# A change to a kernel

A Trainium2 kernel in raw Bass. Each change is traced through the code before it is run; then its result is given, and at the end why.

## The inputs

From the reference program:

~~~python
kernel_name = 'mk_gnn_resnorm_d4_gnn_r32_a93b61'
~~~

The reference program's inputs, by name, type and shape:

~~~text
x: float32 [3125, 256]
src: int32 [50000]
dst: int32 [50000]
edge_attr_50: float32 [50000, 50]
edge_type_2: int32 [50000]
edge_weight: float32 [50000]
L1_gnn_query: float32 [64, 256]
L1_gnn_gate_w1: float32 [512, 256]
L1_gnn_gate_b1: float32 [256]
L1_gnn_gate_w2: float32 [256, 256]
L1_gnn_gate_b2: float32 [256]
L1_gnn_W1: float32 [2, 768, 512]
L1_gnn_q1: float32 [512, 4]
L1_gnn_k1: float32 [512, 4]
L1_gnn_b1: float32 [512]
L1_gnn_W2: float32 [2, 512, 512]
L1_gnn_q2: float32 [512, 4]
L1_gnn_k2: float32 [512, 4]
L1_gnn_b2: float32 [512]
L1_gnn_W3: float32 [2, 512, 128]
L1_gnn_q3: float32 [128, 1]
L1_gnn_k3: float32 [128, 1]
L1_gnn_b3: float32 [128]
L1_gnn_proj_w: float32 [128, 256]
L1_gnn_proj_b: float32 [256]
L2_gnn_aw_W: float32 [256, 256]
L2_gnn_aw_b: float32 [256]
L2_gnn_m1_W: float32 [50, 256]
L2_gnn_m1_b: float32 [256]
L2_gnn_m2_W: float32 [256, 256]
L2_gnn_m2_b: float32 [256]
L2_gnn_o1_W: float32 [256, 256]
L2_gnn_o1_b: float32 [256]
L2_gnn_o2_W: float32 [256, 256]
L2_gnn_o2_b: float32 [256]
L3_gnn_W: float32 [256, 256]
L3_gnn_b: float32 [256]
~~~

## The kernel

This version passes the check below. Parts that the changes do not touch are left out, as marked.

~~~python
from contextlib import ExitStack
import numpy as np
import concourse.bass as bass
from concourse import mybir
F32 = mybir.dt.float32
I32 = mybir.dt.int32
ALU = mybir.AluOpType
ACT = mybir.ActivationFunctionType
AX = mybir.AxisListType
N, E, D = 3125, 50000, 256
P = 125
NT, ET = N // P, E // P
EC = 100
NEC = ET // EC
K = 64
R = 2 * K
# ... lines 17 to 21 left out
NCOL = (STAGES + 2) * G
LV = 6
U = 16
HF = 4
Q4 = U // HF
STEPS = ET + NT - 1
KS = -(-STEPS // U) * U
NODE_SHIFT = 0.5 / P - 0.5
T = 12
NS = KS // T
# ... lines 32 to 37 left out
def host_constants():
# ... lines 39 to 48 left out
    part, heads = np.arange(H4), np.zeros((H4, 8 + T), np.float32)
# ... lines 50 to 54 left out
class Mem:
# ... lines 56 to 64 left out
    def sb(self, name, shape, dt=F32):
        return self.ctx.enter_context(self.nc.sbuf_tensor(f"{self.phase}_{name}_sb", shape, dt))
    def ps(self, name, shape=(128, 512)):
        return self.ctx.enter_context(self.nc.psum_tensor(f"{self.phase}_{name}_ps", list(shape), F32))
    def sem(self, name):
        self.sems.append(self.nc.alloc_semaphore(f"{self.phase}_{name}"))
        return self.sems[-1]
EP, EF = 125, 400
SUBS = 4
WIN = 8
NF = 4
BATCH, NBATCH = 25, 5
SPLIT = 13
def layer0_list(nc, mem, dr, col, turns):
# ... lines 79 to 82 left out
    sn, cs, one = (mem.sb(n, [EP, EF]) for n in ("sn", "cs", "one"))
# ... lines 84 to 87 left out
    offset, total, first = mem.sb("offset", [EP, 1]), mem.sb("total", [EP, 1]), mem.sb("first", [EP, 1])
# ... lines 89 to 105 left out
     packed, added, rho_made, rho_turned, rho_copied, stored) = (mem.sem(n) for n in (
         "landed", "angles", "sines", "ranked", "counted", "wins", "win_made", "plane_made", "turned", "copied",
         "dve_picked", "packed", "added", "rho_made", "rho_turned", "rho_copied", "stored"))
    vec = nc.vector
# ... lines 110 to 115 left out
    with nc.Block() as block:
# ... lines 117 to 126 left out
        def _(dve):
# ... lines 128 to 233 left out
            def gather(b):
                for h in range(2):
# ... lines 236 to 238 left out
                    _, starts = nc.values_load_multi_w_load_instructions(
                        window[0:1, first_row:first_row + n], engines=(mybir.EngineType.DVE,), min_val=0,
                        max_val=(NCOL - WIN) * NF)
                    flat = acc[:].rearrange("k c f -> k (c f)")
                    for r in range(n):
                        here = flat[:, bass.ds(starts[r], WIN * NF)]
# ... lines 245 to 319 left out
def layer0_turn(nc, mem, dr, col, turns, mt):
# ... lines 321 to 344 left out
    vec = nc.vector
# ... lines 346 to 350 left out
    with nc.Block() as block:
        @block.sync
        def _(sp):
# ... lines 354 to 357 left out
            def load(group, q):
                rows = dr["rho"].rearrange("c r -> (c r)")[bass.ds(group * (G * R), G * R)]
                sp.dma_start(rb[q][:].rearrange("p g r -> p (g r)"), rows.partition_broadcast(128)).then_inc(
                    (sems["rb_in0"], sems["rb_in1"])[q], 16)
# ... lines 362 to 575 left out
    k["part"] = mem.sb("k_part", [1, NS, T // HF], I32)
    k["etile"] = mem.sb("k_etile", [1, KS + U], I32)
# ... lines 578 to 584 left out
    k["first"] = mem.sb("k_first", [EC, NEC], I32)
# ... lines 586 to 588 left out
def edge_order(nc, mem, dr, keep):
# ... lines 590 to 600 left out
    cut, one = mem.sb("cut", shape), mem.sb("one", shape)
# ... lines 602 to 617 left out
    landed, floats, counted, placed = (mem.sem("o_" + n) for n in ("landed", "floats", "counted", "placed"))
    stored, back, turned, copied = (mem.sem("o_" + n) for n in ("stored", "back", "turned", "copied"))
    member, summed, taken, cosine = (mem.sem("o_" + n) for n in ("member", "summed", "taken", "cosine"))
    local, ends_made, dl_turned, dl_copied, masked, mask_out = (mem.sem("o_" + n) for n in (
        "local", "ends_made", "dl_turned", "dl_copied", "masked", "mask_out"))
    vec = nc.vector
    def tiles(name):
        return dr[name].rearrange("(c p l) -> p c l", p=EC, l=P)
    with nc.Block() as block:
# ... lines 627 to 649 left out
        def _(pool):
            pool.wait_ge(found, 1)
            for t in range(NT):
                nc.gpsimd.indirect_dma_start(
                    out=near_i[:, t, :], out_offset=None, in_=dr["dst"].rearrange("(e l) -> e l", l=P),
                    in_offset=bass.IndirectOffsetOnAxis(ap=tile_i[:, t:t + 1], axis=0)).then_inc(near_in, 16)
        @block.vector
        def _(dve):
# ... lines 658 to 663 left out
            vec.memset(keep["etile"][:], 0)
# ... lines 665 to 669 left out
            vec.tensor_copy(keep["first"][:], f["dst"][:, :, 0])
# ... lines 671 to 753 left out
                    vec.tensor_tensor(keep["part"][:], apart[:], ends_of[:, :, :, 0], ALU.max)
# ... lines 755 to 763 left out
                    vec.tensor_copy(keep["etile"][0:1, 0:KS], ps[0:1, :]).then_inc(taken, 1)
# ... lines 765 to 808 left out
            for n in range(-(-NS // 4)):
                dve.wait_ge(dl_turned, n + 1)
                count = min(4, NS - 4 * n)
# ... lines 812 to 838 left out
        def _(pe):
# ... lines 840 to 848 left out
            for n, src in enumerate((gapb, one, d1, row, f["src"], cut, eid)):
# ... lines 850 to 853 left out
                last.then_inc(summed, 1)
# ... lines 855 to 877 left out
def source_order(nc, mem, dr, keep, gate):
    src, tile, lane = mem.sb("src", [P, ET]), mem.sb("tile", [P, ET]), mem.sb("lane", [P, ET])
    hot, running = mem.sb("hot", [P, NT, ET]), mem.sb("running", [P, NT, ET])
    before, count, base = mem.sb("before", [P, NT]), mem.sb("count", [P, NT]), mem.sb("base", [P, NT])
    place, step = mem.sb("place", [P, ET]), mem.sb("step", [P, ET])
# ... lines 883 to 887 left out
    landed, blanked, cleared, counted, totals, spread, started, passed, listed = (mem.sem(n) for n in (
        "landed", "blanked", "cleared", "counted", "totals", "spread", "begun", "passed", "listed"))
# ... lines 890 to 892 left out
    vec, mm, pr = nc.vector, nc.tensor.matmul, gate["pr"]
    LOADS = PROJECTION_LOADS + 5
    with nc.Block() as block:
# ... lines 896 to 912 left out
        def _(pe):
            pe.wait_ge(landed, 32)
            pe.wait_ge(counted, 1)
            mm(ps_total[0:NT, 0:1], count[:], ones[:, 0:1], start=True, stop=True).then_inc(totals, 1)
# ... lines 917 to 1020 left out
def group_edges(nc, pool, dr, keep, tiles, sem):
    for t in tiles:
        nc.gpsimd.indirect_dma_start(
            out=dr["grouped"], out_offset=bass.IndirectOffsetOnAxis(ap=keep["place"][:, t:t + 1], axis=0),
            in_=keep["value"][:, t, :], in_offset=None).then_inc(sem, 16)
def put_queries(nc, qe, keep, t, qsb, sem):
    nc.gpsimd.indirect_dma_start(
        out=qe, out_offset=bass.IndirectOffsetOnAxis(ap=keep["q_row"][:, t:t + 1], axis=0),
        in_=qsb[:, t].rearrange("p r h -> p (r h)"), in_offset=None).then_inc(sem, 16)
def node_tiles(nc, keep, first, count):
    _, tiles = nc.values_load_multi_w_load_instructions(keep["nk"][0:1, bass.ds(first, count)], engines=(mybir.EngineType.DVE,),
                                                        min_val=0, max_val=NT - 1)
    return tiles
def part_tiles(nc, keep, s, engine):
    parts = T // HF
    _, values = nc.values_load_multi_w_load_instructions(
        keep["part"][:].rearrange("o s p -> o (s p)")[:, bass.ds(s * parts, parts)], engines=(engine,), min_val=0, max_val=NT)
    return values
def attention(nc, mem, dr, keep, agg, heads, width, layer):
    H, W = heads, width // heads
    F, HT, PART = H * (W + 1), heads * T, P * 2 * heads
# ... lines 1042 to 1046 left out
    gx = mem.sb("gx", [P, 3, T, F + H])
    qs = mem.sb("qs", [P, KS, H])
    first = mem.sb("first", [EC, NEC, 2, H])
# ... lines 1050 to 1055 left out
    sel = mem.sb("sel", [P, 1, T // HF, HF, P])
# ... lines 1057 to 1059 left out
    hot = mem.sb("hot", [H4, 8 + T])
# ... lines 1061 to 1074 left out
    (landed, held, first_in, edge_in, spread, q_summed, q_taken, blank, cleared) = (nm(n) for n in (
        "landed", "held", "first_in", "edge_in", "spread", "q_summed", "q_taken", "blank", "cleared"))
    cut_made, cut_out = nm("cut_made"), [nm(f"cut_out{p}") for p in range(T // HF)]
    x_in, m_in = [nm(f"x{q}") for q in range(3)], [nm(f"m{q}") for q in range(3)]
    (scored, score_turned, ends_made, ends_listed, carried, carry_turned, ready, exped, grown_made, weights_turned,
     weights_made, mask_used, parted, acted, summed, added) = (nm(n) for n in (
         "scored", "score_turned", "ends_made", "ends_listed", "carried", "carry_turned", "ready", "exped", "grown_made",
         "weights_turned", "weights_made", "mask_used", "parted", "acted", "summed", "added"))
    vec, mm = nc.vector, nc.tensor.matmul
    PARTS = T // HF
    with nc.Block() as block:
        @block.gpsimd
        def _(pool):
            for c in range(NEC):
                nc.gpsimd.indirect_dma_start(
                    out=first[:, c].rearrange("p r h -> p (r h)"), out_offset=None, in_=q_table,
                    in_offset=bass.IndirectOffsetOnAxis(ap=keep["first"][:, c:c + 1], axis=0)).then_inc(first_in, 16)
            for step in range(STEPS):
                q, j = step // T % 3, step % T
                if step >= 3 * T and step % HF == 0:
                    pool.wait_ge(summed, step - 2 * T + HF)
                nc.gpsimd.indirect_dma_start(
                    out=gx[:, q, j, :], out_offset=None, in_=table, in_offset=bass.IndirectOffsetOnAxis(
                        ap=keep["row_step"][:, step:step + 1], axis=0)).then_inc(x_in[q], 16)
        @block.sync
        def _(sp):
# ... lines 1101 to 1105 left out
            sp.dma_start(hot[:], dr["c_heads"]).then_inc(landed, 16)
# ... lines 1107 to 1111 left out
            def store_cuts(s):
                for p in range(PARTS):
                    sp.wait_ge(cut_made, s * PARTS + p + 1)
                    sp.dma_start(dr["hots"][:, bass.ds((s * T + p * HF) * P, HF * P)], cuts[:, p].rearrange("p j n -> p (j n)")).then_inc(
# ... lines 1116 to 1131 left out
        def _(act):
            def weights(s):
                act.wait_ge(ready, s + 1)
                nc.scalar.activation(wexp[:], dw[:], ACT.Exp).then_inc(exped, 1)
            def scale(s, q):
                act.wait_ge(weights_made, s + 1)
                for j in range(T):
                    for h in range(H - 1 if j < shared * HF else H):
                        here = gx[:, q, j, h * (W + 1):(h + 1) * (W + 1)]
# ... lines 1141 to 1158 left out
        def _(pe):
# ... lines 1160 to 1185 left out
            def sums(s, q, p, together):
                n = s * T + p * HF
                for j in range(HF):
                    if together:
                        b, flags = p, dict(start=(j == 0), stop=(j == HF - 1))
                        if j == 0:
                            pe.wait_ge(added, n + 1)
                    else:
                        b, flags = (p + j) % 3, dict(start=True, stop=True)
                        pe.wait_ge(added, n + (1 if j < 2 else HF + j - 1))
                    pe.wait_ge(acted, n + j + 1)
                    for half in range(banks):
                        at = p * HF + j
                        last = mm(psa[b][0:P, half, 0:BF], sel[:, 0, p, j, :], gx[:, q, at, half * BF:(half + 1) * BF],
                                  **flags)
                    last.then_inc(summed, 1)
                if not together:
                    pe.wait_ge(added, n + 2 * HF + 1)
            pe.nop().then_inc(summed, T)
# ... lines 1205 to 1242 left out
        def _(dve):
# ... lines 1244 to 1267 left out
            for n in range(HF + 1):
                dve.nop().then_inc(added, 1)
            dve.wait_ge(q_taken, H)
            def score(s, q, landings):
                missing = KS - STEPS if isinstance(s, int) and s == NS - 1 else 0
                dve.wait_ge(x_in[q], landings * (16 * T) - 16 * missing)
# ... lines 1274 to 1277 left out
            def spread_in_tiles(s, q, landings):
                dve.wait_ge(m_in[q], landings * 16)
# ... lines 1280 to 1284 left out
                vec.tensor_tensor(lhs[:], hot[0:HT, 0:H].unsqueeze(1).broadcast_to([HT, 2, H]),
                                  both[:, P - 1:P + 1].unsqueeze(2).broadcast_to([HT, 2, H]), ALU.mult).then_inc(ends_made, 1)
            def spread_over_tiles(s):
                here = bass.ds(s * T, T)
# ... lines 1289 to 1297 left out
                vec.tensor_tensor(wide[:], carry[:].unsqueeze(2).broadcast_to([H, 2, H, T]),
                                  ident[0:H, 0:H].unsqueeze(1).unsqueeze(3).broadcast_to([H, 2, H, T]), ALU.mult).then_inc(
                                      carried, 1)
            def shift(s, q):
# ... lines 1302 to 1310 left out
                dve.nop().then_inc(ready, 1)
# ... lines 1312 to 1321 left out
            def hot_nodes(s, p):
                dve.wait_ge(summed, s * T + p * HF + HF)
# ... lines 1324 to 1326 left out
            def last_head(s, q, p, loads=False):
                tiles = None
                if p < shared:
                    here = gx[:, q, p * HF:p * HF + HF, (H - 1) * (W + 1):F]
# ... lines 1331 to 1342 left out
            def add(n, b, tile, steps):
                dve.wait_ge(summed, n + steps + T)
                here = agg[:, bass.ds(tile, 1), 0:F].rearrange("p o (b f) -> p (o b) f", b=banks)
                vec.tensor_tensor(here, psa[b][0:P, :, 0:BF], here, ALU.add).then_inc(added, steps)
                dve.drain()
            def grow_and_add(n, tile, steps):
                dve.wait_ge(summed, n + steps + T)
                here = agg[:, bass.ds(tile, 1), 0:F].rearrange("p o f -> p (o f)")
# ... lines 1351 to 1354 left out
                last.then_inc(added, steps)
# ... lines 1356 to 1370 left out
            def block_of(s, i, q, ahead):
                nxt, later = (q + 1) % 3, (q + 2) % 3
# ... lines 1373 to 1415 left out
    vec = nc.vector
# ... lines 1417 to 1426 left out
    vec = nc.vector
# ... lines 1428 to 1458 left out
def table_row(pr, xsb, r):
    H, W = pr["heads"], pr["width"] // pr["heads"]
# ... lines 1461 to 1464 left out
def nodes_gate(nc, mem, dr, keep, mt, gate):
    LAST, GN, RING = len(GROUPS) - 1, 4, 3
# ... lines 1467 to 1485 left out
    vec, mm = nc.vector, nc.tensor.matmul
    HALVES = [(g, GROUPS[g][a:a + 2]) for g in range(LAST + 1) for a in range(0, len(GROUPS[g]), 2)]
# ... lines 1488 to 1492 left out
    with nc.Block() as block:
# ... lines 1494 to 1640 left out
        def _(act):
# ... lines 1642 to 1647 left out
            def hidden(g):
                n = len(GROUPS[g]) * P
                act.wait_ge(gh_made, g + 1)
                for o in range(2):
                    last = nc.scalar.activation(ght[:, o, 0:n], psg[:, o, 0:n], ACT.Relu, bias=gc[:, o:o + 1])
                last.then_inc(ght_made, 1)
# ... lines 1654 to 1674 left out
        def _(dve):
            def residual(k):
# ... lines 1677 to 1679 left out
                here = slice(some.start, some.stop)
                vec.tensor_tensor(xn[:, here], psy[0:P, 0:len(some), :], xn[:, here], ALU.add).then_inc(y_taken, 1)
# ... lines 1682 to 1740 left out
def nodes_attend(nc, mem, dr, keep, agg, bias, names, width, heads, first):
    F, H = width, heads
    FW, RING, RAW, AHEAD = F + H, 3, 4, 3
# ... lines 1744 to 1758 left out
    vec, mm = nc.vector, nc.tensor.matmul
    xw = (dr["xw"] if H == 4 else dr["xw1"]).rearrange("(r n) c -> n r c", r=2)
    SCATTERS, BEFORE = (3, 6 * NT) if first else (2, 9 * NT)
    with nc.Block() as block:
        @block.sync
        def _(sp):
            sp.dma_start(bb[:], dr[bias].partition_broadcast(P)).then_inc(bias_in, 16)
            sp.dma_start(ident[:], dr["c_ident"]).then_inc(ident_in, 16)
            def load_kept(t):
                if t >= RAW:
                    sp.wait_ge(kept_used, t - RAW + 1)
                sp.dma_start(kept[:, t % RAW, :], rows(dr["h1"], t)).then_inc(kept_in[t % RAW], 16)
# ... lines 1771 to 1833 left out
        def _(act):
            def take_turned(t):
# ... lines 1836 to 1838 left out
                nc.scalar.activation(ht[:, t % 2].rearrange("p b n -> p (b n)"), pst[t % 2][:, 0:4 * P],
                                     ACT.Relu if first else ACT.Copy).then_inc(ht_made, 1)
# ... lines 1841 to 1850 left out
            def keep_rows(t):
                if first:
                    act.wait_ge(raw_made, t + 1)
                    act.dma_start(rows(dr["h1"], t), raw[:, t % RAW, :]).then_inc(kept_out[t % RAW], 16)
            def fold_kept(t):
                if not first and t < NT:
# ... lines 1857 to 1869 left out
            if first:
# ... lines 1871 to 1873 left out
        def _(dve):
            def attend(t):
                here = agg[:, t, 0:4 * 129].rearrange("p (h c) -> p h c", c=129)
                if t >= RAW:
                    dve.wait_ge(turned, t - RAW + 1)
                    if first:
                        dve.wait_ge(kept_out[t % RAW], 16 * (t // RAW))
                for h in range(4):
                    last = vec.scalar_tensor_tensor(raw[:, t % RAW, 128 * h:128 * h + 128], here[:, h, 0:128], den[:, t, h:h + 1],
                                                    bb[:, 128 * h:128 * h + 128], ALU.mult, ALU.add)
                if first:
# ... lines 1885 to 1905 left out
            vec.tensor_scalar(den[:], agg[:, 0:NT, 0:4 * 129].rearrange("p t (h c) -> p t h c", c=129)[:, :, :, 128], 1e-16, None,
# ... lines 1907 to 1922 left out
def nodes_mix(nc, mem, dr, keep, agg):
    LAST, GN = len(GROUPS) - 1, 4
# ... lines 1925 to 1940 left out
    x_in, grouped = mem.sem("x_in"), mem.sem("grouped")
    h2_out = [mem.sem(f"h2_out{q}") for q in range(2)]
    vec, mm = nc.vector, nc.tensor.matmul
# ... lines 1944 to 1947 left out
    with nc.Block() as block:
        @block.sync
        def _(sp):
# ... lines 1951 to 1956 left out
            for g in range(LAST + 1):
                if g:
                    sp.wait_ge(x_in, 32 * g)
                sp.dma_start(xa[:, tiles(g)], by_node("x0", g)).then_inc(x_in, 16)
                sp.dma_start(xb[:, tiles(g)], by_node("x1", g)).then_inc(x_in, 16)
            for g in range(LAST + 1):
# ... lines 1963 to 1965 left out
                sp.dma_start(by_node("h2", g), hsb[:, g % 2, 0:len(GROUPS[g])]).then_inc(h2_out[g % 2], 16)
# ... lines 1967 to 1970 left out
        def _(pool):
            nc.gpsimd.memset(power[:], -0.5).then_inc(powered, 1)
            pool.wait_ge(powered, 1)
            def root(out, x, g, made, done):
                n = len(GROUPS[g])
                pool.wait_ge(made, g + 1)
# ... lines 1977 to 2063 left out
        def _(dve):
            vec.memset(idle[:], 1.0)
            vec.tensor_scalar(den[:], agg[:, 0:NT, 128], 1e-16, None, ALU.add)
# ... lines 2067 to 2071 left out
            def attend(g):
                if g >= 2:
                    dve.wait_ge(turned, g - 1)
                for j, t in enumerate(GROUPS[g]):
                    last = vec.scalar_tensor_tensor(raw[:, g % 2, j, :], agg[:, t, 0:128], den[:, t:t + 1], b3[:], ALU.mult,
                                                    ALU.add)
                last.then_inc(raw_made, 1)
            def outer_bias(g):
                dve.wait_ge(x_in, 32 * (g + 1))
                vec.tensor_tensor(xa[:, tiles(g)], xa[:, tiles(g)], pb[:].unsqueeze(1).broadcast_to([P, len(GROUPS[g]), D]), ALU.add)
            def take_table(g):
# ... lines 2083 to 2086 left out
                vec.tensor_tensor(hsb[:, g % 2, 0:n], psh[0:P, 0:n, :], ab[:].unsqueeze(1).broadcast_to([P, n, D]), ALU.add).then_inc(
# ... lines 2088 to 2104 left out
                    vec.bn_stats(stats[:, t, :], xb[:, t, :])
                dve.drain()
                for t in GROUPS[g]:
                    vec.bn_aggr(mv[:, t, :], stats[:, t, :])
                dve.drain()
                vec.tensor_scalar(var[:, tiles(g)], mv[:, tiles(g), 1], 1e-5, None, ALU.add).then_inc(var_made, 1)
            def scale(g):
                dve.wait_ge(rsd_made, g + 1)
                for t in GROUPS[g]:
                    last = vec.tensor_scalar(xa[:, t, :], xb[:, t, :], mv[:, t, 0:1], rsd[:, t:t + 1], ALU.subtract, ALU.mult)
                last.then_inc(x2_made, 1)
            attend(0)
            attend(1)
            outer_bias(0)
            dve.drain()
            for g in range(LAST + 2):
                if g <= LAST:
                    squares(g)
                if g:
                    scale(g - 1)
                if g <= LAST:
                    residual(g)
                if g + 1 < LAST:
                    attend(g + 2)
                if g < LAST:
                    outer_bias(g + 1)
# ... lines 2131 to 2229 stand in the diff
                for x, lg, _ in parts:
                    nc.scalar.activation(lg[:], x, ACT.Abs)
                act.drain()
                for x, lg, _ in parts:
                    nc.scalar.activation(lg[:], lg[:], ACT.Exp, scale=-1.0)
                act.drain()
                for x, lg, made in parts[::-1]:
# ... lines 2237 to 2305 stand in the diff
    stats, mv = mem.sb("stats", [P, NT, 6]), mem.sb("mv", [P, NT, 2])
    w1, w2, w3 = (mem.sb(n, [128, 2, D]) for n in ("w1", "w2", "w3"))
    b1, half = mem.sb("b1", [128, 2]), mem.sb("half", [128, 1])
    b2, b3 = mem.sb("b2", [P, D]), mem.sb("b3", [P, D])
    ident = mem.sb("ident", [128, 128])
    at, lg, f1, h1 = (mem.sb(n, [128, 2, GN * P]) for n in ("at", "lg", "f1", "h1"))
    x3t, hs = mem.sb("x3t", [128, 2, GN * P]), mem.sb("hs", [P, 2, GN, D + 1])
    xr = mem.sb("xr", [P, NT, D])
    psa, psf = mem.ps("a", [128, 2, 512]), mem.ps("f", [128, 2, 512])
    pso, psh = mem.ps("o", [128, GN, D]), mem.ps("h", [128, GN, D])
    (landed, powered, blank, turned, at_made, hid, log_made, f1_made, h1_made, o_made, o_taken, var_made, rsd_made, x3_made,
     x3_turned, x3t_made, table, h3_made, x3_out, x_in) = (mem.sem(n) for n in (
         "landed", "powered", "blank", "turned", "at_made", "hid", "log_made", "f1_made", "h1_made", "o_made", "o_taken",
         "var_made", "rsd_made", "x3_made", "x3_turned", "x3t_made", "table", "h3_made", "x3_out", "x_in"))
    grouped = mem.sem("grouped")
    h3_out = [mem.sem(f"h3_out{q}") for q in range(2)]
    vec, mm = nc.vector, nc.tensor.matmul
    def tiles(g):
        return slice(GROUPS[g].start, GROUPS[g].stop)
    def by_node(name, g):
        return dr[name].rearrange("(t p) c -> p t c", p=P)[:, tiles(g)]
    with nc.Block() as block:
        @block.sync
        def _(sp):
            with nc.allow_non_contiguous_dma(reason="a short vector"):
# ... lines 2331 to 2336 left out
            for g in range(LAST + 1):
                if g:
                    sp.wait_ge(x_in, 16 * g)
                sp.dma_start(xr[:, tiles(g)], by_node("x2", g)).then_inc(x_in, 16)
# ... lines 2341 to 2360 left out
        def _(pe):
            def turn(g):
# ... lines 2363 to 2366 left out
                for j, t in enumerate(GROUPS[g]):
                    for b in range(2):
                        last = nc.tensor.transpose(psa[:, b, j * P:j * P + P], agg[:, t, 128 * b:128 * b + 128], ident[0:P, 0:P])
                last.then_inc(turned, 1)
            def hidden(g):
                n = len(GROUPS[g]) * P
                pe.wait_ge(at_made, g + 1)
                if g:
                    pe.wait_ge(f1_made, g)
                for o in range(2):
                    for b in range(2):
                        last = mm(psf[:, o, 0:n], w1[:, b, 128 * o:128 * o + 128], at[:, b, 0:n], start=(b == 0), stop=(b == 1))
                last.then_inc(hid, 1)
            def outer(g):
                pe.wait_ge(h1_made, g + 1)
                if g:
                    pe.wait_ge(o_taken, g)
                for j in range(len(GROUPS[g])):
                    for b in range(2):
                        last = mm(pso[0:P, j, :], h1[:, b, j * P:j * P + P], w2[:, b, :], start=(b == 0), stop=(b == 1))
# ... lines 2387 to 2407 left out
            hidden(0)
            turn(1)
            for g in range(LAST + 2):
                if g < LAST:
                    hidden(g + 1)
# ... lines 2413 to 2420 left out
        def _(act):
# ... lines 2422 to 2424 left out
            def take_turned(g):
                n = len(GROUPS[g]) * P
                act.wait_ge(turned, g + 1)
                if g:
                    act.wait_ge(hid, g)
                nc.scalar.copy(at[:, :, 0:n], psa[:, :, 0:n]).then_inc(at_made, 1)
            def log(g):
                n = len(GROUPS[g]) * P
                act.wait_ge(f1_made, g + 1)
                nc.scalar.activation(lg[:, :, 0:n], f1[:, :, 0:n], ACT.Abs)
                act.drain()
                nc.scalar.activation(lg[:, :, 0:n], lg[:, :, 0:n], ACT.Exp, scale=-1.0)
                act.drain()
                nc.scalar.activation(lg[:, :, 0:n], lg[:, :, 0:n], ACT.Ln, scale=0.5, bias=half[:]).then_inc(log_made, 1)
# ... lines 2439 to 2445 left out
            log(0)
            take_turned(1)
            for g in range(LAST + 2):
                if g < LAST:
                    log(g + 1)
# ... lines 2451 to 2455 left out
        def _(dve):
# ... lines 2457 to 2461 left out
            def bias(g):
                n = len(GROUPS[g]) * P
                dve.wait_ge(hid, g + 1)
# ... lines 2465 to 2468 left out
            def soft(g):
# ... lines 2470 to 2473 left out
                vec.scalar_tensor_tensor(h1[:, :, 0:n], f1[:, :, 0:n], 0.0, lg[:, :, 0:n], ALU.max, ALU.add).then_inc(h1_made, 1)
                dve.drain()
            def residual(g):
                n = len(GROUPS[g])
                dve.wait_ge(o_made, g + 1)
                dve.wait_ge(x_in, 16 * (g + 1))
# ... lines 2480 to 2493 left out
            def outer_bias(g):
                dve.wait_ge(x_in, 16 * (g + 1))
                vec.tensor_tensor(xr[:, tiles(g)], xr[:, tiles(g)], b2[:].unsqueeze(1).broadcast_to([P, len(GROUPS[g]), D]), ALU.add)
            def take_table(g):
# ... lines 2498 to 2501 left out
                vec.tensor_tensor(hs[:, g % 2, 0:n, 0:D], psh[0:P, 0:n, :], b3[:].unsqueeze(1).broadcast_to([P, n, D]), ALU.add).then_inc(
# ... lines 2503 to 2517 left out
def source_mean(nc, mem, dr, keep, agg):
    W, RING = D + 1, 4
    HALVES = STEPS // HF
    TURNS, LEFT = divmod(HALVES, RING)
    gx = mem.sb("gx", [P, RING, HF, W])
    grouped = mem.sb("grouped", [P, KS, 2], I32)
    lane, sel = mem.sb("lane", [P, KS]), mem.sb("sel", [P, 2, HF, P])
# ... lines 2525 to 2529 left out
    listed, landed, x3_in, sel_made, summed, added, var_made, root_made, made, done = (mem.sem(n) for n in (
        "listed", "landed", "x3_in", "sel_made", "summed", "added", "var_made", "root_made", "made", "done"))
    x_in = [mem.sem(f"x{q}") for q in range(RING)]
    vec = nc.vector
# ... lines 2534 to 2536 left out
    with nc.Block() as block:
        @block.sync
        def _(sp):
# ... lines 2540 to 2543 left out
            for g in range(NT // GROUP):
                sp.wait_ge(made, g + 1)
# ... lines 2546 to 2549 left out
        def _(pool):
            pool.wait_ge(listed, 16)
            for step in range(STEPS):
                h, j = step // HF, step % HF
                if h >= RING and j == 0:
                    pool.wait_ge(summed, (h - RING + 2) * HF)
                nc.gpsimd.indirect_dma_start(
                    out=gx[:, h % RING, j, :], out_offset=None, in_=dr["h3"], in_offset=bass.IndirectOffsetOnAxis(
                        ap=grouped[:, step, 0:1], axis=0)).then_inc(x_in[h % RING], 16)
        @block.tensor
        def _(pe):
            pe.nop().then_inc(summed, HF)
            def sums(h, i, q):
                pe.wait_ge(sel_made, h + 1)
                pe.wait_ge(added, h + 1)
                pe.wait_ge(x_in[q], i * (16 * HF) + 16 * HF)
                for j in range(HF):
                    nc.tensor.matmul(pss[q % 2][0:P, j, 0:W], sel[:, q % 2, j, :], gx[:, q, j, :], start=True,
                                     stop=True).then_inc(summed, 1)
            with pe.Fori(0, TURNS) as i:
                for q in range(RING):
                    sums(i * RING + q, i, q)
            for q in range(LEFT):
                sums(TURNS * RING + q, TURNS, q)
# ... lines 2574 to 2578 left out
        def _(dve):
            def pick(h, q):
                vec.tensor_tensor(sel[:, q % 2], iota[0:P, 0:P].unsqueeze(1).broadcast_to([P, HF, P]),
                                  lane[:, bass.ds(h * HF, HF)].unsqueeze(2).broadcast_to([P, HF, P]),
                                  ALU.is_equal).then_inc(sel_made, 1)
            def add(h, q):
                _, tiles = nc.values_load_multi_w_load_instructions(
                    keep["bucket"][0:1, bass.ds(h * HF, HF)], engines=(mybir.EngineType.DVE,), min_val=0, max_val=NT - 1)
                for j in range(HF):
                    dve.wait_ge(summed, h * HF + (HF + j + 1))
                    here = agg[:, bass.ds(tiles[j], 1), 0:W].rearrange("p o f -> p (o f)")
                    vec.tensor_tensor(here, pss[q % 2][0:P, j, 0:W], here, ALU.add)
                    dve.drain()
                dve.nop().then_inc(added, 1)
            for t in range(0, NT + 1, 13):
                vec.memset(agg[:, t:t + 13, 0:W], 0.0)
            dve.nop().then_inc(added, 2)
# ... lines 2596 to 2601 left out
            with dve.Fori(0, TURNS - 1) as i:
# ... lines 2603 to 2605 left out
            for h in range((TURNS - 1) * RING, HALVES):
# ... lines 2607 to 2609 left out
            vec.tensor_scalar(inv[:], agg[:, 0:NT, D], 1.0, None, ALU.max)
# ... lines 2611 to 2614 left out
            for t in range(NT):
                vec.scalar_tensor_tensor(x3[:, t, :], agg[:, t, 0:D], inv[:, t:t + 1], x3[:, t, :], ALU.mult, ALU.add)
# ... lines 2617 to 2627 left out
            for t in range(NT):
                last = vec.tensor_scalar(res[:, t, :], x3[:, t, :], mv[:, t, 0:1], root[:, t:t + 1], ALU.subtract, ALU.mult)
                if t % GROUP == GROUP - 1:
                    last.then_inc(made, 1)
def build(nc, dr):
# ... lines 2633 to 2636 left out
        dr[name] = nc.dram_tensor("scratch_" + name, shape, F32, kind="Internal").ap()
    dr["hots"] = nc.dram_tensor("scratch_hots", (P, KS * P), F32, kind="Internal").ap()
    dr["grouped"] = nc.dram_tensor("scratch_grouped", (P * KS, 2), I32, kind="Internal").ap()
    def phase(name):
        return Mem(nc, name)
    with phase("keep") as keeper:
# ... lines 2643 to 2650 left out
        keep = edge_lists(keeper)
# ... lines 2652 to 2661 left out
        agg = keeper.sb("agg", [P, NT + 1, 516])
# ... lines 2663 to 2696 left out
    dr = {n: nc.dram_tensor("in_" + n, a.shape, mybir.dt.from_np(a.dtype), kind="ExternalInput").ap()
          for n, a in arrays.items()}
# ... lines 2699 to 2702 left out
~~~

## The check

Each version is built for the chip and then run in the instruction-level simulator with its race detector on. The run must end, and the outputs must be finite and agree with the reference within bounds. A version can fail by a data race, a semaphore race, a deadlock, NaN or inf, wrong values, a read of memory that it has not written, or a refusal by the build. The simulator fills memory that was never written with NaN and refuses most reads of bytes that still belong to an earlier tile. The race detector takes semaphore waits and drains, with what follows from them, as order. Queue order serves between TensorE's matmuls and transposes, except in the row-tile case below; on another engine it does not order a compute instruction's write after an earlier compute instruction's read, whatever the distance. It also counts as data races, when nothing orders them, two engines on one PSUM bank and 32-partition quadrant, reads included; two matmuls from different row tiles of one tiling mode into one bank and quadrant; and two Pool instructions in which different Q7 cores both read or both write the same 16 partitions, the cores being counted from each operand's start partition. A wait on an engine's compute instruction covers its earlier compute instructions. Most reads of SBUF or PSUM bytes last written under another tensor's name are refused, padding included.

## Change 1, to the kernel above

~~~diff
--- before.py
+++ after.py
@@ -2131,99 +2131,125 @@
                     dve.drain()
                 if g:
                     take_table(g - 1)
+def quad_tiles(nc, keep, first, count, engine):
+    _, values = nc.values_load_multi_w_load_instructions(
+        keep["part"][:].rearrange("o s p -> o (s p)")[:, bass.ds(first, count)], engines=(engine,), min_val=0, max_val=NT,
+        skip_runtime_bounds_check_because="parts are made on chip as tile numbers below NT, or NT")
+    return values
 def filter_sum(nc, mem, dr, keep, agg):
     C4 = HF * P
-    gx = mem.sb("gx", [P, 2, HF, D])
+    LAP = 4
+    QUADS = STEPS // HF
+    LOOPS = (QUADS - 6) // LAP
+    gx = mem.sb("gx", [P, LAP, HF, D])
     ea = mem.sb("ea", [64, 2, HF, P])
     m1, m2, mb = mem.sb("m1", [64, D]), mem.sb("m2", [128, 2, D]), mem.sb("mb", [P, D])
     half = mem.sb("half", [128, 1])
     lg1, h1 = ([mem.sb(f"{n}{q}", [128, 2, C4]) for q in range(2)] for n in ("lg1", "h1"))
-    f2, lg2 = ([mem.sb(f"{n}{q}", [P, HF, D]) for q in range(2)] for n in ("f2", "lg2"))
-    ms = mem.sb("ms", [P, HF, D])
+    f2, lg2, ms = ([mem.sb(f"{n}{q}", [P, HF, D]) for q in range(2)] for n in ("f2", "lg2", "ms"))
     sel = mem.sb("sel", [P, 2, HF, P])
     ps1, ps2, ps3 = [mem.ps(f"1{q}", [128, 2, 512]) for q in range(2)], mem.ps("2", [128, HF, D]), mem.ps("3", [128, HF, D])
-    (landed, used, ea_free, hid, log1_made, h1_made, filt, f2_made, log2_made, ms_made,
+    (landed, ea_free, hid, log1_made, h1_made, filt, f2_made, log2_made, ms_made,
      summed, added) = (mem.sem(n) for n in (
-         "landed", "used", "ea_free", "hid", "log1_made", "h1_made", "filt",
-         "f2_made", "log2_made", "ms_made", "summed", "added"))
-    x_in, e_in, hot_in = ([mem.sem(f"{n}{q}") for q in range(2)] for n in ("x", "e", "hot"))
+         "landed", "ea_free", "hid", "log1_made", "h1_made", "filt", "f2_made", "log2_made", "ms_made",
+         "summed", "added"))
+    x_in = [mem.sem(f"x{q}") for q in range(LAP)]
+    e_in, hot_in = ([mem.sem(f"{n}{q}") for q in range(2)] for n in ("e", "hot"))
     vec, mm = nc.vector, nc.tensor.matmul
-    TURNS, U2 = STEPS // (2 * HF), 2 * HF
+    def runs(i, r):
+        return not isinstance(i, int) or 0 <= LAP * i + r < QUADS
+    def later(i, r, first):
+        return not isinstance(i, int) or LAP * i + r >= first
+    def laps(engine, lap):
+        lap(-1, LAP)
+        with engine.Fori(0, LOOPS) as i:
+            lap(i, LAP)
+        for i in range(LOOPS, -(-QUADS // LAP)):
+            lap(i, min(LAP, QUADS - i * LAP))
     with nc.Block() as block:
         @block.gpsimd
         def _(pool):
-            pool.wait_ge(landed, 16 * 4)
             for step in range(STEPS):
-                j, q = step % HF, step // HF % 2
-                if j == 0:
-                    pool.wait_ge(used, step // HF + 1)
+                j, n = step % HF, step // HF
+                if j == 0 and n >= LAP:
+                    pool.wait_ge(ms_made, n - LAP + 1)
                 nc.gpsimd.indirect_dma_start(
-                    out=gx[:, q, j, :], out_offset=None, in_=dr["h2"], in_offset=bass.IndirectOffsetOnAxis(
-                        ap=keep["src_step"][:, step:step + 1], axis=0)).then_inc(x_in[q], 16)
+                    out=gx[:, n % LAP, j, :], out_offset=None, in_=dr["h2"], in_offset=bass.IndirectOffsetOnAxis(
+                        ap=keep["src_step"][:, step:step + 1], axis=0)).then_inc(x_in[n % LAP], 16)
         @block.sync
         def _(sp):
             sp.dma_start(m1[0:50, :], dr["L2_gnn_m1_W"]).then_inc(landed, 16)
             sp.dma_start(m1[50:51, :], dr["L2_gnn_m1_b"].rearrange("(o c) -> o c", o=1)).then_inc(landed, 16)
             sp.dma_start(m2[:], dr["L2_gnn_m2_W"].rearrange("(b p) o -> p b o", p=128)).then_inc(landed, 16)
             sp.dma_start(mb[:], dr["L2_gnn_m2_b"].partition_broadcast(P)).then_inc(landed, 16)
-            def load(first, q):
-                for j in range(HF):
-                    tile = sp.value_load(keep["etile"][0:1, bass.ds(first + j, 1)], min_val=0, max_val=ET - 1)
-                    sp.dma_start(ea[0:50, q, j, :], dr["ea_t"][:, bass.ds(tile * P, P)]).then_inc(e_in[q], 16)
-            def load_hots(n, q):
-                sp.dma_start(sel[:, q].rearrange("p j n -> p (j n)"), dr["hots"][:, bass.ds(n * (HF * P), HF * P)]).then_inc(
-                    hot_in[q], 16)
+            def load(i, r):
+                if runs(i, r):
+                    if later(i, r, 2):
+                        sp.wait_ge(hid, i * LAP + r - 1)
+                    for j in range(HF):
+                        tile = sp.value_load(keep["etile"][0:1, bass.ds((i * LAP + r) * HF + j, 1)], min_val=0, max_val=ET - 1)
+                        sp.dma_start(ea[0:50, r % 2, j, :], dr["ea_t"][:, bass.ds(tile * P, P)]).then_inc(e_in[r % 2], 16)
+            def load_hots(i, r):
+                if runs(i, r):
+                    if later(i, r, 2):
+                        sp.wait_ge(summed, i * LAP + r - 1)
+                    sp.dma_start(sel[:, r % 2].rearrange("p j n -> p (j n)"), dr["hots"][:, bass.ds((i * LAP + r) * (HF * P), HF * P)]).then_inc(
+                        hot_in[r % 2], 16)
+            def lap(i, count):
+                for r in range(count):
+                    load(i, r + 5)
+                    load_hots(i, r + 2)
             sp.wait_ge(ea_free, 1)
-            for n in range(5):
-                if n >= 2:
-                    sp.wait_ge(hid, n - 1)
-                load(n * HF, n % 2)
-                if n < 2:
-                    load_hots(n, n)
-            with sp.Fori(0, TURNS - 1) as i:
-                for q in range(2):
-                    sp.wait_ge(hid, 2 * i + q + 4)
-                    load(i * U2 + (q + 5) * HF, 1 - q)
-                    sp.wait_ge(summed, 2 * i + q + 1)
-                    load_hots(2 * i + q + 2, q)
+            load(-1, 4)
+            laps(sp, lap)
             for q in range(2):
-                sp.wait_ge(e_in[q], 16 * HF * (TURNS + 2 - q))
-                sp.wait_ge(hot_in[q], 16 * TURNS)
+                sp.wait_ge(e_in[q], 16 * HF * (QUADS // 2))
+                sp.wait_ge(hot_in[q], 16 * (QUADS // 2))
         @block.tensor
         def _(pe):
-            def hidden(n, q, landings):
-                pe.wait_ge(e_in[q], landings)
-                if not isinstance(n, int) or n > 1:
-                    pe.wait_ge(h1_made, n - 1)
-                for o in range(2):
-                    last = mm(ps1[q][:, o, 0:C4], m1[0:51, 128 * o:128 * o + 128],
-                              ea[0:51, q].rearrange("p j e -> p (j e)"), start=True, stop=True)
-                last.then_inc(hid, 1)
-            def filters(n, q):
-                pe.wait_ge(h1_made, n + 1)
-                if not isinstance(n, int) or n:
-                    pe.wait_ge(f2_made, n)
-                for j in range(HF):
-                    for b in range(2):
-                        last = mm(ps2[0:P, j, :], h1[q][:, b, j * P:j * P + P], m2[:, b, :], start=(b == 0), stop=(b == 1))
-                last.then_inc(filt, 1)
+            def hidden(i, r):
+                if runs(i, r):
+                    pe.wait_ge(e_in[r % 2], i * (LAP // 2 * 16 * HF) + (r // 2 + 1) * (16 * HF))
+                    if later(i, r, 2):
+                        pe.wait_ge(h1_made, i * LAP + r - 1)
+                    for o in range(2):
+                        last = mm(ps1[r % 2][:, o, 0:C4], m1[0:51, 128 * o:128 * o + 128],
+                                  ea[0:51, r % 2].rearrange("p j e -> p (j e)"), start=True, stop=True)
+                    last.then_inc(hid, 1)
+            def filters(i, r):
+                if runs(i, r):
+                    pe.wait_ge(h1_made, i * LAP + r + 1)
+                    if later(i, r, 1):
+                        pe.wait_ge(f2_made, i * LAP + r)
+                    for j in range(HF):
+                        for b in range(2):
+                            last = mm(ps2[0:P, j, :], h1[r % 2][:, b, j * P:j * P + P], m2[:, b, :], start=(b == 0), stop=(b == 1))
+                    last.then_inc(filt, 1)
+            def sums(i, r, tile):
+                def ready():
+                    pe.wait_ge(ms_made, i * LAP + r + 1)
+                    pe.wait_ge(added, i * LAP + r + 1)
+                    pe.wait_ge(hot_in[r % 2], i * (LAP // 2 * 16) + (r // 2 + 1) * 16)
+                with pe.If(tile < NT):
+                    ready()
+                    for j in range(HF):
+                        last = mm(ps3[0:P, 0, :], sel[:, r % 2, j, :], ms[r % 2][:, j, :], start=(j == 0), stop=(j == HF - 1))
+                    last.then_inc(summed, 1)
+                with pe.If(tile > NT - 1):
+                    ready()
+                    for j in range(HF):
+                        last = mm(ps3[0:P, j, :], sel[:, r % 2, j, :], ms[r % 2][:, j, :], start=True, stop=True)
+                    last.then_inc(summed, 1)
+            def lap(i, count):
+                if runs(i, 0):
+                    tiles = quad_tiles(nc, keep, i * LAP, count, mybir.EngineType.PE)
+                for r in range(count):
+                    hidden(i, r + 4)
+                    if runs(i, r):
+                        sums(i, r, tiles[r])
+                    filters(i, r + 3)
             pe.wait_ge(landed, 16 * 4)
-            hidden(0, 0, 16 * HF)
-            hidden(1, 1, 16 * HF)
-            filters(0, 0)
-            hidden(2, 0, 32 * HF)
-            filters(1, 1)
-            with pe.Fori(0, TURNS) as i:
-                for q in range(2):
-                    n = 2 * i + q
-                    hidden(n + 3, 1 - q, (i + 2 + q) * (16 * HF))
-                    filters(n + 2, q)
-                    pe.wait_ge(ms_made, n + 1)
-                    pe.wait_ge(added, n + 1)
-                    pe.wait_ge(hot_in[q], i * 16 + 16)
-                    for j in range(HF):
-                        last = mm(ps3[0:P, j, :], sel[:, q, j, :], ms[:, j, :], start=True, stop=True)
-                    last.then_inc(summed, 1)
+            laps(pe, lap)
         @block.scalar
         def _(act):
             def log(parts):
@@ -2237,69 +2263,75 @@
                     nc.scalar.activation(lg[:], lg[:], ACT.Ln, scale=0.5, bias=half[0:lg.shape[0], :]).then_inc(made, 1)
             hidden = [(ps1[q][:, :, 0:C4], lg1[q], log1_made) for q in range(2)]
             filters = [(f2[q][:], lg2[q], log2_made) for q in range(2)]
+            def lap(i, count):
+                for r in range(count):
+                    parts = []
+                    if runs(i, r + 1):
+                        act.wait_ge(f2_made, i * LAP + r + 2)
+                        parts.append(filters[(r + 1) % 2])
+                    if runs(i, r + 3):
+                        act.wait_ge(hid, i * LAP + r + 4)
+                        parts.append(hidden[(r + 3) % 2])
+                    log(parts)
             nc.scalar.preload_act_table_set("natural_log_exp_and_others")
             act.wait_ge(ea_free, 1)
-            act.wait_ge(hid, 1)
-            log([hidden[0]])
-            act.wait_ge(hid, 2)
-            log([hidden[1]])
-            act.wait_ge(h1_made, 1)
-            act.wait_ge(hid, 3)
-            act.wait_ge(f2_made, 1)
-            log([filters[0], hidden[0]])
-            with act.Fori(0, TURNS) as i:
-                for q in range(2):
-                    n = 2 * i + q
-                    act.wait_ge(h1_made, n + 2)
-                    act.wait_ge(hid, n + 4)
-                    act.wait_ge(f2_made, n + 2)
-                    log([filters[1 - q], hidden[1 - q]])
+            laps(act, lap)
         @block.vector
         def _(dve):
-            def make_h1(n, q):
-                dve.wait_ge(log1_made, n + 1)
-                if not isinstance(n, int) or n >= 2:
-                    dve.wait_ge(filt, n - 1)
-                vec.scalar_tensor_tensor(h1[q][:], ps1[q][:, :, 0:C4], 0.0, lg1[q][:], ALU.max, ALU.add).then_inc(h1_made, 1)
-            def make_f2(n, q):
-                dve.wait_ge(filt, n + 1)
-                vec.tensor_tensor(f2[q][:], ps2[0:P], mb[:].unsqueeze(1).broadcast_to([P, HF, D]), ALU.add).then_inc(
-                    f2_made, 1)
+            def make_h1(i, r):
+                if runs(i, r):
+                    dve.wait_ge(log1_made, i * LAP + r + 1)
+                    if later(i, r, 2):
+                        dve.wait_ge(filt, i * LAP + r - 1)
+                    vec.scalar_tensor_tensor(h1[r % 2][:], ps1[r % 2][:, :, 0:C4], 0.0, lg1[r % 2][:], ALU.max, ALU.add).then_inc(
+                        h1_made, 1)
+            def make_f2(i, r):
+                if runs(i, r):
+                    dve.wait_ge(filt, i * LAP + r + 1)
+                    vec.tensor_tensor(f2[r % 2][:], ps2[0:P], mb[:].unsqueeze(1).broadcast_to([P, HF, D]), ALU.add).then_inc(
+                        f2_made, 1)
+            def products(i, r):
+                if runs(i, r):
+                    dve.wait_ge(log2_made, i * LAP + r + 1)
+                    vec.scalar_tensor_tensor(f2[r % 2][:], f2[r % 2][:], 0.0, lg2[r % 2][:], ALU.max, ALU.add)
+                    dve.drain()
+                    dve.wait_ge(x_in[r % LAP], i * (16 * HF) + (r // LAP + 1) * (16 * HF))
+                    vec.tensor_tensor(ms[r % 2][:], f2[r % 2][:], gx[:, r % LAP], ALU.mult).then_inc(ms_made, 1)
+            def add(i, r, tile):
+                def one(to, j):
+                    here = agg[:, bass.ds(to, 1), 0:D].rearrange("p o f -> p (o f)")
+                    last = vec.tensor_tensor(here, ps3[0:P, j, :], here, ALU.add)
+                    dve.drain()
+                    return last
+                with dve.If(tile < NT):
+                    dve.wait_ge(summed, i * LAP + r + 1)
+                    one(tile, 0)
+                with dve.If(tile > NT - 1):
+                    dve.wait_ge(summed, i * LAP + r + 1)
+                    tiles = node_tiles(nc, keep, (i * LAP + r) * HF, HF)
+                    for j in range(HF):
+                        one(tiles[j], j)
+                dve.nop().then_inc(added, 1)
+            def lap(i, count):
+                for r in range(count):
+                    make_f2(i, r + 2)
+                    make_h1(i, r + 3)
+                    if r == 0 and runs(i, 0):
+                        tiles = quad_tiles(nc, keep, i * LAP, count, mybir.EngineType.DVE)
+                    products(i, r + 1)
+                    if runs(i, r):
+                        add(i, r, tiles[r])
             for q in range(2):
                 vec.memset(ea[:, q], 1.0)
             vec.memset(half[:], 0.5)
+            dve.drain()
+            dve.nop().then_inc(ea_free, 1)
             for t in range(0, NT + 1, 13):
                 vec.memset(agg[:, t:t + 13, 0:D], 0.0)
             dve.drain()
-            for sem in (ea_free, added, used, used):
-                dve.nop().then_inc(sem, 1)
+            dve.nop().then_inc(added, 1)
             dve.wait_ge(landed, 16 * 4)
-            make_h1(0, 0)
-            make_h1(1, 1)
-            make_f2(0, 0)
-            make_h1(2, 0)
-            make_f2(1, 1)
-            with dve.Fori(0, TURNS) as i:
-                for q in range(2):
-                    n = 2 * i + q
-                    dve.wait_ge(log2_made, n + 1)
-                    vec.scalar_tensor_tensor(f2[q][:], f2[q][:], 0.0, lg2[q][:], ALU.max, ALU.add)
-                    tiles = node_tiles(nc, keep, i * U2 + q * HF, HF // 2)
-                    dve.drain()
-                    dve.wait_ge(x_in[q], (i + 1) * (16 * HF))
-                    vec.tensor_tensor(ms[:], f2[q][:], gx[:, q], ALU.mult)
-                    tiles += node_tiles(nc, keep, i * U2 + q * HF + HF // 2, HF // 2)
-                    dve.drain()
-                    dve.nop().then_inc(ms_made, 1)
-                    dve.nop().then_inc(used, 1)
-                    make_h1(n + 3, 1 - q)
-                    make_f2(n + 2, q)
-                    dve.wait_ge(summed, n + 1)
-                    for j in range(HF):
-                        here = agg[:, bass.ds(tiles[j], 1), 0:D].rearrange("p o f -> p (o f)")
-                        vec.tensor_tensor(here, ps3[0:P, j, :], here, ALU.add)
-                        dve.drain()
-                    dve.nop().then_inc(added, 1)
+            laps(dve, lap)
 def nodes_filter(nc, mem, dr, keep, agg):
     LAST, GN = len(GROUPS) - 1, 4
     var, rsd, power = mem.sb("var", [P, NT]), mem.sb("rsd", [P, NT]), mem.sb("power", [P, GN])
~~~

### Trace

1. The hunks, in order.
- `quad_tiles`: new helper loading `keep["part"]` values into one engine's registers.
- Buffers: `gx` grows from 2 to 4 slots and `ms` from 1 to 2. PSUM tensors stay the same; `used` goes; `x_in` becomes four semaphores.
- `runs`, `later`, `laps`: a shared schedule, lap -1, then a `Fori`, then a tail.
- Pool: the waits on `landed` and `used` go; a wait on `ms_made` replaces them.
- SP: `load` runs five quads ahead, `load_hots` two.
- PE: `hidden` +4, `sums` under `If`, `filters` +3.
- ACT: the waits on `h1_made` go.
- DVE: order `make_f2` +2, `make_h1` +3, `products` +1, `add` +0; the drain after `ms` goes; `ea_free` is signalled before the `agg` memsets.

2. Schedule. `STEPS` = 400+25-1 = 424, so `QUADS` = 106 and `LOOPS` = 100//4 = 25. Laps are -1, then 0..24 in `Fori`, then 25 with 4 and 26 with 2 quads. Call n = 4i+r. The largest symbolic quad is 4·24+3+5 = 104, below 106, so `runs` returning True for a symbolic `i` is sound.

3. SP. `load(-1, 4)` is quad 0; lap -1 loads 1..4; trip i loads 4i+5..4i+8, the last being 104; lap 25 loads 105 only. `load_hots` gives 0 and 1 in lap -1, 2..101 in the loop and 102..105 in lap 25. Each parity gets 53, which matches `QUADS // 2`. Quad Q waits `hid` >= Q-1, so `hidden(Q-2)` has finished with that `ea` slot. `load_hots` waits `summed` >= Q-1 for the same reason. Quad Q+2's DMAs on `e_in` start only after `hidden(Q)` consumed the full count, so two landings never mix.

4. Wait values. `hidden` at i=-1, r=4 waits -128+3·64 = 64; r=6 gives 128; a middle trip i=10, r=5 (quad 45, 23rd odd one) gives 1280+192 = 1472 = 23·64. `products` at i=-1, r=4 waits -64+128 = 64 on `x_in[0]`. `hot_in` at i=0, r=0 waits 16. All agree with the landings.

5. Pool. Quad n >= 4 waits `ms_made` >= n-3, meaning `products(n-4)` read that `gx` slot and had consumed its `x_in` count. Quads 0..3 write fresh slots. Could they clash with the previous phase? The old first waits followed only signals made in this block; attention's own gather starts without a wait. The phase code in `Mem` is left out, so nothing more is claimed.

6. Deadlock. In iteration n the PE's `hidden(n+4)` needs `h1_made` >= n+3 (DVE iteration n-1), `sums(n)` needs `products(n)` (DVE n-1), and `filters(n+3)` needs `make_h1(n+3)` and `make_f2(n+2)` (DVE n, ahead of `add(n)`). ACT n needs `hidden(n+3)` and `make_f2(n+1)`, both from n-1. DVE's `make_f2(n+2)` needs `filters(n+2)` from PE n-1. Every edge points to an earlier place, so no cycle closes.

7. ACT's removed waits on `h1_made`: may `lg1[Q%2]` be overwritten while `make_h1(Q-2)` reads it? ACT waits `hid` >= Q+1, and `hidden(Q)` itself sat behind `pe.wait_ge(h1_made, i * LAP + r - 1)`, so the order follows transitively. `lg2` for Q follows `f2_made` >= Q+1, and the reader of the old `lg2` on DVE, the first instruction of `products(Q-2)`, is drained before that.

8. PSUM. `ps1` takes 4 banks, `ps2` 2, `ps3` 2: eight. In the single-tile branch, four matmuls accumulate in slot 0 with `start` on j=0 only, nothing else opening a group in that bank meanwhile. In the other branch each matmul has its own `start=True`, and a later `start` clears bits rather than data, as the Trainium skill's PSUM page states. Exactly one branch runs, with one increment of `summed`. `sums(n)` waits `added` >= n+1; `added` starts at 1 after the `agg` memsets, and each `add` drains before its nop increments. PE and DVE alternate on `ps3`.

9. Indices and space. `part` is [1, 36, 3], 108 values, one per quad; index 105 is inside. `agg` has 26 tiles. Growth is 8192+4096 bytes a partition. Attention's `gx` alone is 3·12·520·4 = 74,880 bytes, above this phase's total of about 69,000, beside the same `agg`.

10. `f2`, after the drain behind `ms` was removed. `products(n)` ends with `vec.tensor_tensor(ms[r % 2][:], f2[r % 2][:], gx[:, r % LAP], ALU.mult).then_inc(ms_made, 1)`, a read of `f2[n%2]`. The next writer of that buffer is `make_f2(n+2)`, `vec.tensor_tensor(f2[r % 2][:], ps2[0:P], ...)`, on the same engine. In iteration n-1 the order is `products(n)`, then `add(n-1)`; iteration n opens with `make_f2(n+2)`. For a middle n, such as 40, `add(39)` calls `one`, which has `dve.drain()`, and that closes it.

11. The first trips. Iteration -1 (lap -1, r=3): `make_f2(1)`, `make_h1(2)`, `products(0)`, and then `if runs(i, r):` with 4·(-1)+3 = -1, False, so no `add` and no drain. Iteration 0 (first `Fori` trip, r=0): `make_f2(2)` writes `f2[0]`, with `dve.wait_ge(filt, i * LAP + r + 1)` = 3 in front. `quad_tiles` comes later. The drain inside `products(0)` stands before the `ms` multiply, not after it.

12. Does `filt` >= 3 imply that the multiply ended? `filters(2)` is issued in PE iteration -1, where `sums(-1)` does not run. Its waits are `h1_made` >= 3 (from `make_h1(2)`, issued before `products(0)`) and `f2_made` >= 2. The earlier PE waits are `landed`, `e_in` up to quad 3, `h1_made` >= 2 and `f2_made` >= 1; SP's loads for those wait on `hid` and `ea_free`. The first wait on `ms_made` in the PE is in `sums(0)`, in iteration 0, after `filters(2)`. So no chain reaches back to the multiply.

13. Does anything else order it? The DVE's queue order does not serve for a write after an earlier read under the check, whatever the distance. The only other thing between is the loop entry of `engine.Fori`, and no printed line gives it a drain. The read of `f2[0]` by `products(0)` and the write by `make_f2(2)` stay unordered on every schedule.

14. Remaining places. `ms[Q%2]` is rewritten after `add(Q-2)` waited `summed`. `h1` waits `filt` >= Q-1. The tail's `products(105)` is followed by `add(104)`. `half` and `ea` are drained before `ea_free`.

15. Weighing: deadlock, counts, PSUM and the new tile indices hold. The one fault is the `f2[0]` write after read at the seam between lap -1 and the first loop trip; it does not depend on timing. Residual doubt is an unseen ordering at the loop entry. The forecast is a data race.

Verdict before the run: it fails with a data race (chance of passing: 14 in 100).

### Result

The version failed with a data race.

~~~text
RaceCondition: Single-core race (core 0)
WRITE(filter_f20_sb) without proper synchronization with prior op READ(filter_f20_sb) which is DVE instruction #5565, but this WRITE is only synchronized with DVE instructions through #5564.
Prior Instruction I-35139 : DVE TensorTensor wait:S[filter_x0]>=64 out=[dt.float32@filter_ms0_sb_set:[[1024, 125], [1, 1024]]] in=[dt.float32@filter_f20_sb_set:[[1024, 125], [1, 1024]], dt.float32@filter_gx_sb_set:[[4096, 125], [1, 1024]]] op=AluOpType.mult  update:S[filter_ms_made]++1
Current Instruction I-35150 : DVE TensorTensor wait:S[filter_filt]>=R[DVE_tmp_35147] out=[dt.float32@filter_f20_sb_set:[[1024, 125], [1, 1024]]] in=[dt.float32@filter_2_ps_set:[[1024, 125], [1, 1024]], dt.float32@filter_mb_sb_set:[[256, 125], [0, 4], [1, 256]]] op=AluOpType.add  update:S[filter_f2_made]++1
~~~

## Trying a fix

Steps 11 to 13 found this fault: I-35139, DVE #5565, is the `products(0)` multiply reading `filter_f20_sb`, and I-35150 is `make_f2(2)`, synchronized only through #5564. A repair can drain after that multiply wherever `add`, which otherwise supplies the drain, is skipped.

~~~diff
--- before.py
+++ after.py
@@ -2322,4 +2322,6 @@
                     if runs(i, r):
                         add(i, r, tiles[r])
+                    else:
+                        dve.drain()
             for q in range(2):
                 vec.memset(ea[:, q], 1.0)
~~~

The new drain follows `products(0)` in lap -1, before `make_f2(2)` in the first loop trip. Later trips keep the drains inside `add`. It changes no semaphore count and no buffer, and it waits only for DVE work whose inputs do not depend on what comes after it, so no cycle arises. The remaining risk is a second fault in the loop or in a later part of the run, which the early stop hid. Chance of passing: 86 in 100.

The patched version passed the check.

The run confirms that draining where `add` is skipped cures the fault and leaves none that the check sees; the patched version was not run on a chip. The drain also runs at r = 0 to 2 of lap -1, where no multiply precedes it, so those three are not needed. A drain behind the multiply in `products` would also serve, but in every trip. A drain is not the only repair: the check also takes semaphore waits as order, so a DVE wait for `ms_made` >= 1 between that multiply and `make_f2(2)` would order the two as well.

## Why change 1 failed

The deciding rule is the check's own: off TensorE, queue order does not order a compute instruction's write after an earlier compute instruction's read. Before the change a `dve.drain()` stood between the multiply into `ms` and `make_f2`. From quad 1 on, the drain in `add` does that work.

Whether a chip would be harmed is not settled by these runs: the stale results that the Trainium skill's VectorE page reports between unsynchronised DVE instructions are of a read after a write, and the fault here is a write after a read.

The trace in hindsight. The forecast was right. Steps 11 and 12 decided it, and both hold.

The recounts hold: 106 quads, 25 loop trips, largest symbolic quad 104, `e_in` 1472 for quad 45, 69,060 bytes against "about 69,000", 74,880 for attention's `gx`.

Step 13 rested on no printed drain at the `Fori` entry; the message settles that the entry orders nothing here. Step 5 left the clash with the previous phase open because `Mem`'s lines are left out; the patched version, which has the same gather, shows that the check finds none.

To carry over. When a drain is moved out of a pipelined body and a later stage's drain is relied on instead, run the prologue lap by hand: where that stage is skipped, check that the next write to the buffer is ordered after its last read.
